# A change to a kernel

A Trainium2 kernel in raw Bass. Each change is traced through the code before it is run; then its result is given, and at the end why.

## The inputs

From the reference program:

~~~python
kernel_name = 'mk_hybrid_d1_jaxref_r8_b0eea7'
~~~

The reference program's inputs, by name, type and shape:

~~~text
L0_attn_a_x: float32 [4, 1024, 128]
L0_attn_a_Wv: float32 [128, 256]
L0_attn_a_bv: float32 [256]
L0_attn_a_Wg: float32 [128, 256]
L0_attn_a_bg: float32 [256]
L0_attn_a_Win: float32 [128, 128]
L0_attn_a_bin_: float32 [128]
L0_attn_a_Wout: float32 [256, 128]
L0_attn_a_bout: float32 [128]
L0_attn_a_g_qq: float32 [128]
L0_attn_a_b_qq: float32 [128]
L0_attn_a_g_qk: float32 [128]
L0_attn_a_b_qk: float32 [128]
L0_attn_a_g_lq: float32 [128]
L0_attn_a_b_lq: float32 [128]
L0_attn_a_g_lk: float32 [128]
L0_attn_a_b_lk: float32 [128]
L0_attn_b_q_w: float32 [16, 64, 128]
L0_attn_b_q_b: float32 [16, 1, 64]
L0_attn_b_k_w: float32 [16, 64, 128]
L0_attn_b_k_b: float32 [16, 1, 64]
L0_attn_b_v_w: float32 [16, 64, 128]
L0_attn_b_v_b: float32 [16, 1, 64]
L0_attn_b_l_w: float32 [128, 1024]
L0_attn_b_l_b: float32 [1, 128]
L0_ffn_Wr: float32 [128, 8]
L0_ffn_W1: float32 [8, 128, 512]
L0_ffn_b1: float32 [8, 512]
L0_ffn_W2: float32 [8, 512, 128]
L0_ffn_b2: float32 [8, 128]
~~~

## The kernel

This version passes the check below. Parts that the changes do not touch are left out, as marked.

~~~python
from contextlib import ExitStack
import concourse.bass as bass
from concourse import mybir
F32 = mybir.dt.float32
F32R = mybir.dt.float32r
BF16 = mybir.dt.bfloat16
U32 = mybir.dt.uint32
I32 = mybir.dt.int32
ALU = mybir.AluOpType
ACT = mybir.ActivationFunctionType
X_AXIS = mybir.AxisListType.X
P = 128
B = 4
S = 1024
T = S // P
# ... lines 16 to 19 left out
E = 8
CAP = int(S / E * 1.25)
HID = 512
HC = HID // P
SLOTS = E * CAP
ST = SLOTS // P
HEADS = 16
HD = 64
# ... lines 28 to 32 left out
def bass_hybrid(nc, x, wv, bv, wg, win, wout, bout, cols_a, wr, w1, b1, w2, b2, wqkv, bqk, bvv, wl, bl, out):
    with ExitStack() as keep:
        def sb(name, shape, dt=F32, stack=keep):
            return stack.enter_context(nc.sbuf_tensor(name, shape, dt))
        def sem(name):
            return keep.enter_context(nc.semaphore(name))
        bank = keep.enter_context(nc.psum_tensor("bank", [P, 8, HALF], F32))
        xres = sb("xres", [P, B * T, P])
        xhat = sb("xhat", [P, T, P])
        xhat_r = sb("xhat_r", [P, T, P])
        xT = sb("xT", [P, S])
        xT_r = sb("xT_r", [P, S])
# ... lines 45 to 58 left out
        before = sb("before", [P, P], BF16)
        ones = sb("ones", [P, P], BF16)
        rev = sb("rev", [P, E])
        rowbase = sb("rowbase", [P, B, E])
# ... lines 63 to 94 left out
        f_lg, f_pos, f_str, f_h, f_y, f_ytr = (sem(n) for n in ("f_lg", "f_pos", "f_str", "f_h", "f_y", "f_ytr"))
        f_sub, f_exp, f_m, f_idx = sem("f_sub"), sem("f_exp"), sem("f_m"), sem("f_idx")
        f_kept = sem("f_kept")
        f_xs, f_ha, f_ya, f_ys = (sem(n) for n in ("f_xs", "f_ha", "f_ya", "f_ys"))
# ... lines 99 to 105 left out
        c_ctx = [sem("c_ctx0"), sem("c_ctx1")]
        c_out, c_res = sem("c_out"), sem("c_res")
        m_xhat, m_tr, m_xT = (sem(n) for n in ("m_xhat", "m_tr", "m_xT"))
        g_full, g_free, g_xhat, g_exp, g_chosen, g_idx = (sem(n) for n in ("g_full", "g_free", "g_xhat", "g_exp", "g_chosen", "g_idx"))
        g_sc, g_ld, g_st, g_comb = (sem(n) for n in ("g_sc", "g_ld", "g_st", "g_comb"))
# ... lines 111 to 116 stand in the diff
            engine.wait_ge(s, value)
            engine.sem_inc(waits, 1)
        class Steps:
            def __init__(self, engine, s):
                self.engine, self.sem, self.n = engine, s, 0
            def wait(self):
                self.engine.wait_ge(self.sem, self.n)
            def done(self, ins):
                self.n = self.n + 1
                ins.then_inc(self.sem, 1)
            def then(self, ins):
                self.done(ins)
                self.wait()
        per_row = {
# ... lines 131 to 133 left out
            f_lg: 1, f_pos: 1, f_str: 3, f_h: E, f_y: E, f_ytr: 3, f_sub: 1, f_exp: 1, f_m: 1, f_idx: 1,
            f_xs: 3, f_ha: E, f_ya: E, f_ys: 3, f_ld: 16, f_st: 16, f_comb: 2 * T,
# ... lines 136 to 138 left out
        def shift_vector(v, step, c0, done, n=T):
            c = slice(c0, c0 + n)
            step.wait()
            nc.vector.scalar_tensor_tensor(out=shift[:, c], in0=meanvar[:, c, 0], scalar=-1.0, in1=rstd[:, c],
                                           op0=ALU.mult, op1=ALU.mult).then_inc(done, 1)
# ... lines 144 to 156 left out
        def xhat_scalar(c0, b, xh, half, done):
            for t in range(4 * half, 4 * half + 4):
                c = c0 + t
                ins = nc.scalar.activation(xh[:, t, :], row_of(b, t), ACT.Identity, bias=shift[:, c:c + 1], scale=rstd[:, c:c + 1])
            ins.then_inc(done, 1)
# ... lines 162 to 187 left out
        def bias_gpsimd(p, row):
            xb = xres[:, row * T:(row + 1) * T, :]
            p.wait_ge(la_xhat, 2 * (row + 1))
            nc.gpsimd.tensor_tensor(xb, xb, bout_sb[:].unsqueeze(1).to_broadcast([P, T, P]), ALU.add).then_inc(a_bias, 1)
        def xT_scalar(a, row, bk):
            for h in range(2):
                c = slice(h * HALF, (h + 1) * HALF)
                a.wait_ge(la_tr, 2 * row + h + 1)
                nc.scalar.activation(xT[:, c], bank[:, bk + h, :], ACT.Copy).then_inc(la_xT, 1)
                a.wait_ge(la_xT, 2 * row + h + 1)
                nc.scalar.activation(xT_hi[:, c], xT[:, c], ACT.Copy).then_inc(la_hi, 1)
        def xT_lo_vector(v, row):
            for h in range(2):
                c = slice(h * HALF, (h + 1) * HALF)
                v.wait_ge(la_hi, 2 * row + h + 1)
                nc.vector.tensor_tensor(xT_lo[:, c], xT[:, c], xT_hi[:, c].bitcast(F32), ALU.subtract).then_inc(la_lo, 1)
# ... lines 204 to 215 left out
        def route_turn_scalar(a, k, bk):
            for h in range(2):
                a.wait_ge(lf_tr, 2 * k + h + 1)
                nc.scalar.activation(xT_r[:, h * HALF:(h + 1) * HALF], bank[:, bk + h, :], ACT.Copy).then_inc(lf_xT, 1)
        def cols(i, n=P):
            return slice(i * n, (i + 1) * n)
# ... lines 222 to 224 left out
        lg, ex, pr, eq, key, pr2, tmp = (small(n) for n in ("lg", "ex", "pr", "eq", "key", "pr2", "tmp"))
        oh, oh_row, oh_kept = (sb(n, [P, 2, T, E], stack=stage_f) for n in ("oh", "oh_row", "oh_kept"))
        chosen = small("chosen", BF16)
        rowmat, keepmat = small("rowmat"), small("keepmat")
# ... lines 229 to 231 left out
        kept = sb("kept", [P, 2, T], stack=stage_f)
        wtok = sb("wtok", [P, 2, T], stack=stage_f)
        wtok_ring = sb("wtok_ring", [P, B, 2 * T], stack=stage_f)
        rowf = sb("rowf", [P, 2, T], stack=stage_f)
# ... lines 236 to 239 left out
        slots_sb = sb("slots_sb", [P, ST, P], stack=stage_f)
# ... lines 241 to 245 left out
        TR = [(2, 0, 4), (3, 4, 8), (4, 8, ST)]
        def over_e(t):
            return t.unsqueeze(2).to_broadcast([P, T, E])
# ... lines 249 to 253 left out
        def positions(pe, m, at):
# ... lines 255 to 259 left out
            for t in range(T - 1):
                ins = nc.tensor.matmul(pos[:, t + 1:T, :], ones[:], chosen[:, t:t + 1, :].to_broadcast([P, T - 1 - t, E]),
                                       start=False, stop=(t == T - 2))
            ins.then_inc(f_pos, 1)
        def slots_tensor(pe, m, src, places):
            pe.wait_ge(f_ld, 16 * (m + 1))
            for bk, lo, hi in places:
# ... lines 267 to 273 stand in the diff
                for c in range(HC):
                    ins = nc.tensor.matmul(bank[:, 2 + 2 * (e % 2) + c // 2, cols(c % 2, CAP)], w1_sb[:, e, cols(c)],
                                           xsT[:, cols(e, CAP)], start=True, stop=True)
                ins.then_inc(f_h, 1)
            def down(e):
                if e == 0 and residual:
                    pe.wait_ge(*residual)
                pe.wait_ge(f_ha, E * m + e + 1)
                if e >= 2:
                    pe.wait_ge(f_ya, E * m + e - 1)
                for c in range(HC):
                    ins = nc.tensor.matmul(bank[:, 6 + e % 2, 0:CAP], w2_sb[:, e, c, :], hT[:, e % 2, c, :],
                                           start=(c == 0), stop=(c == HC - 1))
                ins.then_inc(f_y, 1)
            pe.wait_ge(f_xs, 3 * m + 2)
            up(0)
            for e in range(1, E):
                if e == 1:
                    pe.wait_ge(f_xs, 3 * (m + 1))
                up(e)
                down(e - 1)
                beside(e)
# ... lines 296 to 302 stand in the diff
        def third_places_tensor(pe):
            def beside(e):
                if e == 1:
                    positions(pe, 3, POS_F)
            return beside
        def first_norm_tensor(pe):
            def beside(e):
# ... lines 310 to 316 left out
            return beside
        def first_norm_scalar(a):
            def beside(e):
                if e == E:
                    for h in range(2):
                        c = slice(h * HALF, (h + 1) * HALF)
                        a.wait_ge(m_tr, h + 1)
                        nc.scalar.activation(xT[:, c], bank[:, LN_MAIN + h, :], ACT.Copy).then_inc(m_xT, 1)
            return beside
        def probs_scalar(a, m):
            a.wait_ge(f_sub, m + 1)
            nc.scalar.activation(ex[:], lg[:], ACT.Exp).then_inc(f_exp, 1)
        def slots_scalar(a, m, places):
# ... lines 330 to 336 stand in the diff
                a.wait_ge(f_h, E * m + e + 1)
                for c in range(HC):
                    ins = nc.scalar.activation(hT[:, e % 2, c, :], bank[:, 2 + 2 * (e % 2) + c // 2, cols(c % 2, CAP)],
                                               ACT.Relu, bias=b1_sb[:, e * HC + c:e * HC + c + 1])
                ins.then_inc(f_ha, 1)
            def answer(e):
                a.wait_ge(f_y, E * m + e + 1)
                nc.scalar.activation(yT[:, cols(e, CAP)], bank[:, 6 + e % 2, 0:CAP], ACT.Identity,
                                     bias=b2_sb[:, e:e + 1]).then_inc(f_ya, 1)
            hidden(0)
            for e in range(1, E):
                hidden(e)
                answer(e - 1)
# ... lines 350 to 355 stand in the diff
                a.wait_ge(f_ytr, 3 * m + i + 1)
                nc.scalar.activation(slots_sb[:, lo:hi, :], bank[:, bk, 0:(hi - lo) * P].rearrange("p (t c) -> p t c", c=P),
                                     ACT.Copy).then_inc(f_ys, 1)
        def logits_vector(v, step, m, bk):
            v.wait_ge(f_lg, m + 1)
            logits = bank[:, bk, 0:T * E].rearrange("p (t e) -> p t e", e=E)
            step.then(nc.vector.tensor_reduce(nmax[:], logits, X_AXIS, ALU.max))
            nc.vector.tensor_tensor(lg[:], logits, over_e(nmax[:]), ALU.subtract).then_inc(f_sub, 1)
        def choose_vector(v, step, m):
# ... lines 365 to 367 left out
            step.then(nc.vector.tensor_reduce(rsum[:], ex[:], X_AXIS, ALU.add))
            step.then(nc.vector.reciprocal(rinv[:], rsum[:]))
            step.then(nc.vector.tensor_tensor(pr[:], ex[:], over_e(rinv[:]), ALU.mult))
            p_now = pr
            for k in range(2):
                step.then(nc.vector.tensor_reduce(ptop[:, k, :], p_now[:], X_AXIS, ALU.max))
                step.then(nc.vector.tensor_tensor(eq[:], p_now[:], over_e(ptop[:, k, :]), ALU.is_equal))
                step.then(nc.vector.tensor_tensor(key[:], eq[:], rev[:].unsqueeze(1).to_broadcast([P, T, E]), ALU.mult))
                step.then(nc.vector.tensor_reduce(rk[:], key[:], X_AXIS, ALU.max))
                step.then(nc.vector.tensor_tensor(oh[:, k], key[:], over_e(rk[:]), ALU.is_equal))
                if k == 0:
                    step.then(nc.vector.scalar_tensor_tensor(out=pr2[:], in0=oh[:, 0], scalar=-2.0, in1=pr[:],
                                                             op0=ALU.mult, op1=ALU.add))
                    p_now = pr2
            nc.vector.tensor_tensor(chosen[:], oh[:, 0], oh[:, 1], ALU.add).then_inc(f_m, 1)
        def over_experts_gpsimd(step, dst, src, n, op):
            a, b = halves_4[:, 0:n, :], halves_2[:, 0:n, :]
            step.then(nc.gpsimd.tensor_tensor(a, src[:, :, 0:4], src[:, :, 4:8], op))
            step.then(nc.gpsimd.tensor_tensor(b, a[:, :, 0:2], a[:, :, 2:4], op))
            step.then(nc.gpsimd.tensor_tensor(dst.unsqueeze(2), b[:, :, 0:1], b[:, :, 1:2], op))
        def kept_vector(v, step, m, at):
# ... lines 389 to 393 left out
            step.done(nc.vector.tensor_scalar(keepmat[:], pos, float(CAP), None, ALU.is_lt))
            nc.vector.tensor_scalar(tmp[:], pos, float(CAP - 1), None, ALU.min).then_inc(f_kept, 1)
        def place_gpsimd(p, step, m):
            b = m - 1
            p.wait_ge(f_kept, m)
            step.then(nc.gpsimd.tensor_tensor(rowmat[:], tmp[:], rowbase[:, b:b + 1, :].to_broadcast([P, T, E]), ALU.add))
            for k in range(2):
                step.done(nc.gpsimd.tensor_tensor(oh_row[:, k], oh[:, k], rowmat[:], ALU.mult))
                step.done(nc.gpsimd.tensor_tensor(oh_kept[:, k], oh[:, k], keepmat[:], ALU.mult))
            step.wait()
            over_experts_gpsimd(step, rowf[:].rearrange("p k t -> p (k t)"), oh_row[:].rearrange("p k t e -> p (k t) e"), 2 * T, ALU.add)
            over_experts_gpsimd(step, kept[:].rearrange("p k t -> p (k t)"), oh_kept[:].rearrange("p k t e -> p (k t) e"), 2 * T, ALU.add)
            step.done(nc.gpsimd.tensor_copy(row_ring[:, b, :], rowf[:].rearrange("p k t -> p (k t)")))
            step.done(nc.gpsimd.tensor_scalar(skip[:], kept[:], -SKIPPED, SKIPPED, ALU.mult, ALU.add))
            step.done(nc.gpsimd.tensor_tensor(wtok_ring[:, b, :], ptop[:].rearrange("p k t -> p (k t)"),
                                              kept[:].rearrange("p k t -> p (k t)"), ALU.mult))
            step.wait()
            step.then(nc.gpsimd.tensor_tensor(skip[:], rowf[:], skip[:], ALU.add))
# ... lines 412 to 414 left out
        def combine_tiles(v, step, m, b, k, tiles):
# ... lines 416 to 422 left out
            for t in tiles:
                xr = xres[:, bass.ds(b * T + t, 1), :].rearrange("p a c -> p (a c)")
                nc.vector.scalar_tensor_tensor(out=xr, in0=yg[:, k, t, :], scalar=wtok[:, k, t:t + 1], in1=xr,
                                               op0=ALU.mult, op1=ALU.add).then_inc(f_comb, 1)
# ... lines 427 to 480 left out
        def load_slots(sp, m, b):
            hold(sp, f_st, 16 * m)
            hold(sp, f_sc, 256 * m)
            sp.dma_start(slots_sb[:], xslots[bass.ds(b * SLOTS, SLOTS), :].rearrange("(i p) c -> p i c", p=P)).then_inc(f_ld, 16)
        def store_slots(sp, m, b):
            hold(sp, f_ys, 3 * (m + 1))
            sp.dma_start(yslots[bass.ds(b * SLOTS, SLOTS), :].rearrange("(i p) c -> p i c", p=P), slots_sb[:]).then_inc(f_st, 16)
        stage_a = ExitStack()
        xhat_r1 = sb("xhat_r1", [P, T, P], stack=stage_a)
        xT_hi, xT_lo = (sb(n, [P, S], F32R, stack=stage_a) for n in ("xT_hi", "xT_lo"))
# ... lines 491 to 498 left out
        base = sb("base", [P, S], stack=stage_a)
        qqT, qkT, lqT, lkT = (sb(n, [P, S], stack=stage_a) for n in ("qqT", "qkT", "lqT", "lkT"))
        gateT = sb("gateT", [P, EH, S], stack=stage_a)
        vact = sb("vact", [P, T, INNER], stack=stage_a)
        lk = sb("lk", [P, T, P], stack=stage_a)
        relu_m = sb("relu_m", [P, S], stack=stage_a)
        attnT = sb("attnT", [P, S], stack=stage_a)
# ... lines 506 to 509 left out
        def a_tensor(pe, row, route=None, places=None, turn=False, slots=None):
# ... lines 511 to 518 left out
            if places is not None:
                positions(pe, places + 1, POS_A)
                pe.wait_ge(f_kept, places + 1)
# ... lines 522 to 584 left out
            if slots is not None:
                pe.wait_ge(a_state, 7 * (r + 1))
                pe.wait_ge(a_gated, 4 * r + 2)
                slots_tensor(pe, slots, slots_sb, TR)
# ... lines 589 to 595 left out
        def a_scalar(a, row, route=None, turn=False):
# ... lines 597 to 606 left out
            nc.scalar.activation(lqT[:], base[:], ACT.Identity, bias=ca[:, 8:9], scale=ca[:, 7:8]).then_inc(a_lq, 1)
# ... lines 608 to 610 left out
            for h in range(2):
                a.wait_ge(a_lktr, 2 * r + h + 1)
                nc.scalar.activation(lk[:, 4 * h:4 * h + 4, :], bank[:, 4 + h, :].rearrange("p (t c) -> p t c", c=P),
                                     ACT.Copy).then_inc(a_lkt, 1)
# ... lines 615 to 627 left out
        def a_residual_vector(v, row):
            r = row + 1
            v.wait_ge(a_bias, row + 1)
            for h in range(2):
                v.wait_ge(a_out, 2 * r + h + 1)
                xr = xres[:, row * T + 4 * h:row * T + 4 * h + 4, :]
                nc.vector.tensor_tensor(xr, bank[:, 6 + h, :].rearrange("p (t c) -> p t c", c=P), xr, ALU.add).then_inc(a_res, 1)
            hold(v, a_res, 2 * r + 2)
        def a_vector(v, step, row, route=None, places=None):
# ... lines 637 to 647 left out
            for dst, c in ((lkT, 9), (qkT, 5), (qqT, 3)):
                nc.vector.tensor_scalar(dst[:], base[:], ca[:, c:c + 1], ca[:, c + 1:c + 2], ALU.mult, ALU.add).then_inc(a_feat, 1)
            for k in range(4):
                v.wait_ge(a_vproj, 4 * r + k + 1)
                nc.vector.tensor_tensor(vact[:, 2 * k:2 * k + 2, :], bank[:, V_BANK[k], :].rearrange("p (t c) -> p t c", c=INNER),
                                        bv_sb[:].unsqueeze(1).to_broadcast([P, 2, INNER]), ALU.add).then_inc(a_vbias, 1)
# ... lines 654 to 658 left out
            for h in range(2):
                v.wait_ge(a_sq, 2 * r + h + 1)
                nc.vector.scalar_tensor_tensor(
                    out=relu_m[:, cols(h, HALF)].rearrange("p (t c) -> p t c", c=P),
                    in0=bank[:, 2 + h, :].rearrange("p (t c) -> p t c", c=P), scalar=0.0,
                    in1=m_quad[:].unsqueeze(1).to_broadcast([P, 4, P]), op0=ALU.max, op1=ALU.mult).then_inc(a_u, 1)
            for h in range(2):
                v.wait_ge(a_sl, 2 * r + h + 1)
                step.done(nc.vector.tensor_tensor(
                    attnT[:, cols(h, HALF)].rearrange("p (t c) -> p t c", c=P),
                    bank[:, h, :].rearrange("p (t c) -> p t c", c=P),
                    m_lin[:].unsqueeze(1).to_broadcast([P, 4, P]), ALU.mult))
            step.wait()
            for h in range(2):
                v.wait_ge(a_usq, 2 * r + h + 1)
                nc.vector.tensor_tensor(attnT[:, cols(h, HALF)], relu_m[:, cols(h, HALF)], attnT[:, cols(h, HALF)],
                                        ALU.add).then_inc(a_at, 1)
            for t in range(1, T):
# ... lines 677 to 680 left out
                else:
                    v.wait_ge(a_state, 7 * r + t - 1)
                    nc.vector.tensor_tensor(state[:, t, :], kv, state[:, t - 1, :], ALU.add).then_inc(a_state, 1)
            for e in range(EH):
# ... lines 685 to 688 left out
                for h in range(2):
                    v.wait_ge(a_o, 4 * r + 2 * e + h + 1)
                    nc.vector.tensor_tensor(gateT[:, e, cols(h, HALF)], bank[:, (2 if e == 0 else 0) + h, :],
                                            gateT[:, e, cols(h, HALF)], ALU.mult).then_inc(a_gated, 1)
# ... lines 693 to 704 left out
        qst = [sb(f"q{i}", [P, S], stack=stage_c) for i in range(2)]
        kst = [sb(f"k{i}", [P, S], stack=stage_c) for i in range(2)]
        kst2 = [sb(f"ks{i}", [P, S], stack=stage_c) for i in range(2)]
        vst = [sb(f"v{i}", [P, T, P], stack=stage_c) for i in range(2)]
        prob = [[sb(f"prob{i}{h}", [P, S], stack=stage_c) for h in range(2)] for i in range(3)]
# ... lines 710 to 714 left out
        ctxT = [sb(f"ctxT{i}", [P, S], stack=stage_c) for i in range(2)]
        xTs = [xT, sb("xT1", [P, S], stack=stage_c)]
# ... lines 717 to 725 left out
        def chunks_of(b):
            out = {13: ("xr", 0), 14: ("xr", 1), 15: ("lg", 0), 19: ("pos", 0)}
# ... lines 728 to 731 left out
            for i in range(3):
                out[33 + i] = ("slots", i)
                out[60 + i] = ("answers", i)
# ... lines 735 to 806 left out
        def out_vector(v, pi, n, src):
# ... lines 808 to 811 left out
            xr = xres[:, b * T + 4 * n:b * T + 4 * n + 4, :]
            xr = xr.rearrange("p (b t) c -> p b t c", b=2)
            nc.vector.tensor_tensor(xr, src.rearrange("p b (t c) -> p b t c", c=P), xr, ALU.add).then_inc(c_res, 1)
        def qk_evac(a, pi, k, src):
# ... lines 816 to 820 left out
            c, scale = ((2, 1.0), (2, 1.0), (0, HD ** -0.5), (1, HD ** -0.5))[k]
            nc.scalar.activation(dst, src, ACT.Identity, bias=bqk_sb[:, row, c:c + 1], scale=scale).then_inc(c_hi, 1)
        def v_evac(v, pi, k, src):
            v.wait_ge(c_proj, 6 * pi + k + 1)
            nc.vector.tensor_tensor(vst[pi % 2][:, 4 * (k - 4):4 * (k - 3), :].rearrange("p (b t) c -> p b t c", b=2),
                                    src.rearrange("p b (t c) -> p b t c", c=P),
                                    bvv_sb[:, pi % PAIRS, :].unsqueeze(1).unsqueeze(1).to_broadcast([P, 2, 2, P]), ALU.add).then_inc(c_pev, 1)
# ... lines 828 to 878 left out
        def scale_v(v, step, g):
# ... lines 880 to 884 left out
            nc.vector.tensor_tensor(vsc[s][:].rearrange("p (h c) -> p h c", c=HD),
                                    vst[pi % 2][:, j, :].rearrange("p (h c) -> p h c", c=HD),
                                    zinv[:, 2 * s:2 * s + 2].unsqueeze(2).to_broadcast([P, 2, HD]), ALU.mult).then_inc(c_vs, 1)
# ... lines 888 to 892 left out
        def ctx_high_scalar(a, pi):
# ... lines 894 to 896 left out
            nc.scalar.activation(ctxT[pi % 2][:, cols(1, HALF)], bank[:, CX[1], :], ACT.Copy).then_inc(c_ctx[1], 1)
# ... lines 898 to 932 left out
        def turned(bk, lo, hi, src, r):
            for t in range(lo, hi):
                for c in range(2):
                    ins = nc.tensor.matmul(bank[rows(c), bk, cols(2 * t + r, HD)], src(t)[rows(r), rows(c)], ident[rows(r), rows(r)],
                                           start=True, stop=True)
            return ins
        def chunk_piece(pe, g, r, first, q):
# ... lines 940 to 943 left out
            if kind == "xr":
                ins = turned(bk, 2 * q, 2 * q + 2, lambda t: xhat_r[:, 4 * i + t, :], r)
            elif kind == "ln":
                ins = turned(bk, 2 * q, 2 * q + 2, lambda t: xhat[:, 4 * i + t, :], r)
            elif kind == "slots":
                count = TR[i][2] - TR[i][1]
                ins = turned(bk, q * count // 2, (q + 1) * count // 2, lambda t: slots_sb[:, TR[i][1] + t, :], r)
            elif kind == "answers":
                count = TR[i][2] - TR[i][1]
                ins = turned(bk, q * count // 2, (q + 1) * count // 2, lambda t: yT[:, cols(TR[i][1] + t)], r)
# ... lines 954 to 958 left out
            elif kind == "pos":
# ... lines 960 to 964 left out
                for t in (range(3) if q == 0 else range(3, T - 1)):
                    for c in range(2):
                        ins = nc.tensor.matmul(pos[rows(c), t + 1:T, :], ones[rows(r), rows(c)],
                                               chosen[rows(r), t:t + 1, :].to_broadcast([HD, T - 1 - t, E]),
# ... lines 969 to 980 left out
        def chunk_scalar(a, g):
# ... lines 982 to 991 left out
            if kind == "xr":
                nc.scalar.activation(xT_r[:, cols(i, HALF)], src, ACT.Copy).then_inc(g_free, 1)
            elif kind == "ln":
                nc.scalar.activation(xTs[(b + 1) % 2][:, cols(i, HALF)], src, ACT.Copy).then_inc(g_free, 1)
            elif kind == "slots":
                lo, hi = TR[i][1:]
                nc.scalar.activation(xsT[:, lo * P:hi * P], src[:, 0:(hi - lo) * P], ACT.Copy).then_inc(g_free, 1)
            elif kind == "answers":
                lo, hi = TR[i][1:]
                nc.scalar.activation(slots_sb[:, lo:hi, :], src[:, 0:(hi - lo) * P].rearrange("p (t c) -> p t c", c=P),
                                     ACT.Copy).then_inc(g_free, 1)
# ... lines 1003 to 1010 left out
        def row_of(b, t):
            return xres[:, b * T + t, :]
        def stats_vector(v, step, c0, b, tiles):
            for t in tiles:
                step.done(nc.vector.bn_stats(stats[:, c0 + t, :], row_of(b, t)))
        def aggr_vector(v, step, c0):
            step.wait()
            for t in range(T):
                ins = nc.vector.bn_aggr(meanvar[:, c0 + t, :], stats[:, c0 + t, :])
            step.done(ins)
        def newton_vector(v, step, c0, rounds, first, n=T):
            c = slice(c0, c0 + n)
            y, z = rstd[:, c], newton[:, c]
            step.wait()
            if first:
                step.then(nc.vector.tensor_scalar(varp[:, c], meanvar[:, c, 1], EPS, None, ALU.add))
                step.done(nc.vector.tensor_scalar(half_var[:, c], varp[:, c], -0.5, None, ALU.mult))
                step.then(nc.vector.tensor_scalar(z.bitcast(I32), varp[:, c].bitcast(I32), 1, None, ALU.arith_shift_right))
                step.then(nc.vector.tensor_tensor(y.bitcast(I32), magic[:, c], z.bitcast(I32), ALU.subtract))
            for _ in range(rounds):
                step.then(nc.vector.tensor_tensor(z, y, y, ALU.mult))
                step.then(nc.vector.tensor_tensor(z, z, half_var[:, c], ALU.mult))
                step.then(nc.vector.scalar_tensor_tensor(out=y, in0=z, scalar=1.5, in1=y, op0=ALU.add, op1=ALU.mult))
        def xhat_vector(v, c0, b, xh, half, done):
            for t in range(4 * half, 4 * half + 4):
                c = c0 + t
                ins = nc.vector.tensor_scalar(xh[:, t, :], row_of(b, t), meanvar[:, c, 0:1], rstd[:, c:c + 1], ALU.subtract, ALU.mult)
            ins.then_inc(done, 1)
        def c_norm_vector(v, step, b, piece):
# ... lines 1040 to 1054 left out
            else:
                xb = xres[:, b * T:(b + 1) * T, :]
                v.wait_ge(m_xhat, 2 * (b + 1))
                step.done(nc.vector.tensor_tensor(xb, xb, bl_sb[:].unsqueeze(1).to_broadcast([P, T, P]), ALU.add))
# ... lines 1059 to 1076 left out
        def f_route_vector(v, step, b, piece):
# ... lines 1078 to 1080 left out
            def best(k, p_now):
                step.then(nc.vector.tensor_reduce(ptop[:, k, :], p_now[:], X_AXIS, ALU.max))
                step.then(nc.vector.tensor_tensor(eq[:], p_now[:], over_e(ptop[:, k, :]), ALU.is_equal))
                step.then(nc.vector.tensor_tensor(key[:], eq[:], rev[:].unsqueeze(1).to_broadcast([P, T, E]), ALU.mult))
                step.then(nc.vector.tensor_reduce(rk[:], key[:], X_AXIS, ALU.max))
                step.then(nc.vector.tensor_tensor(oh[:, k], key[:], over_e(rk[:]), ALU.is_equal))
            if piece == 0:
                v.wait_ge(g_full, n_lg + 1)
                step.then(nc.vector.tensor_reduce(nmax[:], logits, X_AXIS, ALU.max))
                nc.vector.tensor_tensor(lg[:], logits, over_e(nmax[:]), ALU.subtract).then_inc(g_free, 1)
            elif piece == 1:
                v.wait_ge(g_exp, b + 1)
                step.then(nc.vector.tensor_reduce(rsum[:], ex[:], X_AXIS, ALU.add))
                step.then(nc.vector.reciprocal(rinv[:], rsum[:]))
                step.then(nc.vector.tensor_tensor(pr[:], ex[:], over_e(rinv[:]), ALU.mult))
                best(0, pr)
            elif piece == 2:
                step.then(nc.vector.scalar_tensor_tensor(out=pr2[:], in0=oh[:, 0], scalar=-2.0, in1=pr[:],
                                                         op0=ALU.mult, op1=ALU.add))
                best(1, pr2)
                nc.vector.tensor_tensor(chosen[:], oh[:, 0], oh[:, 1], ALU.add).then_inc(g_chosen, 1)
            elif piece == 3:
                v.wait_ge(g_full, n_pos + 1)
                step.done(nc.vector.tensor_scalar(keepmat[:], logits, float(CAP), None, ALU.is_lt))
                nc.vector.tensor_scalar(tmp[:], logits, float(CAP - 1), None, ALU.min).then_inc(g_free, 1)
                v.wait_ge(g_free, n_pos + 1)
                step.then(nc.vector.tensor_tensor(rowmat[:], tmp[:], rowbase[:, fb:fb + 1, :].to_broadcast([P, T, E]), ALU.add))
                step.done(nc.vector.tensor_tensor(oh_row[:], oh[:], rowmat[:].unsqueeze(1).to_broadcast([P, 2, T, E]), ALU.mult))
                step.then(nc.vector.tensor_tensor(oh_kept[:], oh[:], keepmat[:].unsqueeze(1).to_broadcast([P, 2, T, E]), ALU.mult))
            else:
                step.done(nc.vector.tensor_reduce(rowf[:], oh_row[:], X_AXIS, ALU.add))
                step.then(nc.vector.tensor_reduce(kept[:], oh_kept[:], X_AXIS, ALU.add))
                step.done(nc.vector.tensor_copy(row_ring[:, fb, :], rowf[:].rearrange("p k t -> p (k t)")))
                step.then(nc.vector.tensor_scalar(skip[:], kept[:], -SKIPPED, SKIPPED, ALU.mult, ALU.add))
                step.done(nc.vector.tensor_tensor(wtok_ring[:, fb, :], ptop[:].rearrange("p k t -> p (k t)"),
                                                  kept[:].rearrange("p k t -> p (k t)"), ALU.mult))
                nc.vector.tensor_tensor(row_s[:], rowf[:], skip[:], ALU.add).then_inc(g_idx, 1)
        def f_combine_vector(v, step, b, k, tiles):
            fb = (b - 2) % B
            v.wait_ge(g_ga[k], 16 * T * b)
            if k == 0:
                step.wait()
            else:
                v.wait_ge(g_comb, 2 * T * (b - 1) + T)
            for t in tiles:
                c = k * T + t
                nc.vector.scalar_tensor_tensor(out=row_of(fb, t), in0=yg[:, k, t, :], scalar=wtok_ring[:, fb, c:c + 1], in1=row_of(fb, t),
                                               op0=ALU.mult, op1=ALU.add).then_inc(g_comb, 1)
        def first_combine_vector(v, step, fb, k, tiles):
            v.wait_ge(*((f_ga[k], 16 * T * 2) if fb == 1 else (f_gb[k], 16 * T)))
            if k == 0:
                step.wait()
# ... lines 1133 to 1135 left out
            for t in tiles:
                c = k * T + t
                nc.vector.scalar_tensor_tensor(out=row_of(fb, t), in0=src[:, k, t, :], scalar=wtok_ring[:, fb, c:c + 1], in1=row_of(fb, t),
                                               op0=ALU.mult, op1=ALU.add).then_inc(f_comb, 1)
        COMBINE = {5: (0, 0, 4), 6: (0, 4, 8), 14: (1, 0, 4), 15: (1, 4, 8)}
        COMBINE_0 = {5: (1, 0, 0, 4), 6: (1, 0, 4, 8), 14: (1, 1, 0, 4), 15: (1, 1, 4, 8),
                     31: (2, 0, 0, 4), 32: (2, 0, 4, 8), 33: (2, 1, 0, 4), 34: (2, 1, 4, 8)}
        def side_vector(v, step, g):
            b, s = g // STEPS, g % STEPS
            if b == 0 and s in COMBINE_0:
                fb, k, lo, hi = COMBINE_0[s]
                first_combine_vector(v, step, fb, k, range(lo, hi))
            if b > 0 and s in COMBINE:
                k, lo, hi = COMBINE[s]
                f_combine_vector(v, step, b, k, range(lo, hi))
# ... lines 1151 to 1160 left out
        def c_tensor(pe):
            for k in range(6):
                if k == 3:
                    pe.wait_ge(f_ys, 3 * B)
# ... lines 1165 to 1258 left out
            slots_tensor(pe, B, slots_sb, TR[:2] + [(0, *TR[2][1:])])
# ... lines 1260 to 1279 left out
        def c_vector(v, step):
            v.wait_ge(load_c, 48)
            bq = bqk_sb[:, :, 0:2]
            nc.vector.tensor_scalar(bq, bq, HD ** -0.5, None, ALU.mult).then_inc(c_bias, 1)
# ... lines 1284 to 1313 left out
        def store_out(sp, b):
            sp.dma_start(out[b * S:(b + 1) * S, :].rearrange("(t p) c -> p t c", p=P),
                         xres[:, b * T:(b + 1) * T, :]).then_inc(stored, 16)
        def c_sync(sp):
            k_swap(sp, 0)
            for g in range(LAST + 1):
# ... lines 1320 to 1324 left out
                if s == 31:
# ... lines 1326 to 1330 left out
                    sp.dma_start(slots_sb[:], xslots[slots, :].rearrange("(i p) c -> p i c", p=P)).then_inc(g_ld if b < B - 1 else f_ld, 16)
                if s == 63 and b < B - 1:
                    hold(sp, g_free, chunk_at(b, 62) + 1)
                    sp.dma_start(yslots[slots, :].rearrange("(i p) c -> p i c", p=P), slots_sb[:]).then_inc(g_st, 16)
# ... lines 1335 to 1339 left out
        def first_gathers(p):
            for fb, dst, done, g0 in ((1, yg, f_ga, 1), (2, yg2, f_gb, 9)):
                hold(p, f_comb, 2 * T * 2)
                hold(p, f_st, 16 * (fb + 2))
                for k in range(2):
                    for t in range(T):
# ... lines 1346 to 1348 left out
                        nc.gpsimd.indirect_dma_start(out=dst[:, k, t, :], out_offset=None, in_=yslots[:, :],
                                                     in_offset=bass.IndirectOffsetOnAxis(ap=row_ring[:, fb, c:c + 1], axis=0),
                                                     bounds_check=B * SLOTS - 1, oob_is_err=False).then_inc(done[k], 16)
# ... lines 1352 to 1381 left out
                c_gather(p, b + 1, range(2))
            c_scatter(p, B - 1)
        stage_c.close()
        stage_t = ExitStack()
# ... lines 1386 to 1392 stand in the diff
        xh_hi, xh_lo = (sb(n, [P, T, P], F32R, stack=stage_t) for n in ("xh_hi", "xh_lo"))
        kept_e, place = (sb(n, [P, T, E], stack=stage_t) for n in ("kept_e", "place"))
        SPREAD = [(0, 0, 4), (1, 4, 8), (5, 8, ST)]
        def split_last(p, step):
            hold(p, lf_xhat, 2 * B)
            for h in range(2):
                t = slice(4 * h, 4 * h + 4)
                nc.gpsimd.tensor_copy(xh_hi[:, t, :], xhat_r[:, t, :]).then_inc(t_hi, 1)
                p.wait_ge(t_hi, h + 1)
                nc.gpsimd.tensor_tensor(xh_lo[:, t, :], xhat_r[:, t, :], xh_hi[:, t, :].bitcast(F32), ALU.subtract).then_inc(t_lo, 1)
            for k in range(2):
# ... lines 1404 to 1418 stand in the diff
            p.wait_ge(g_sc, 256 * B)
            nc.gpsimd.tensor_copy(row_s[:], skip[:]).then_inc(f_idx, 1)
            hold(p, f_idx, B + 1)
            for k in range(2):
# ... lines 1423 to 1426 left out
        def spread_vector(v, step, m, b):
            v.wait_ge(f_pos, m + 1)
            pos = bank[:, 1, 0:T * E].rearrange("p (t e) -> p t e", e=E)
            step.done(nc.vector.tensor_scalar(keepmat[:], pos, float(CAP), None, ALU.is_lt))
            nc.vector.tensor_scalar(tmp[:], pos, float(CAP - 1), None, ALU.min).then_inc(f_kept, 1)
            step.then(nc.vector.tensor_tensor(key[:], oh[:, 0], oh[:, 1], ALU.add))
# ... lines 1433 to 1470 stand in the diff
                pe.wait_ge(t_oh, t + 1)
                for bk, lo, hi in SPREAD:
                    for part in (xh_hi, xh_lo):
                        ins = nc.tensor.matmul(bank[:, bk, 0:(hi - lo) * P], part[:, t, :],
                                               oh_t[t][:, lo * P:hi * P],
# ... lines 1476 to 1478 left out
        def last_norm_tensor(pe):
            def beside(e):
# ... lines 1481 to 1485 left out
            return beside
        def last_norm_scalar(a):
            def beside(e):
# ... lines 1489 to 1492 left out
            return beside
        stage_t.close()
        block = keep.enter_context(nc.Block())
        @block.sync
        def _(sp):
            xv = x.rearrange("(t p) c -> p t c", p=P)
            sp.dma_start(xres[:, 0:T, :], xv[:, 0:T, :]).then_inc(load_x0, 16)
# ... lines 1500 to 1504 left out
            sp.dma_start(xres[:, T:, :], xv[:, T:, :]).then_inc(load_x, 16)
# ... lines 1506 to 1524 left out
            store_slots(sp, 2, 1)
            store_slots(sp, 3, 2)
            c_sync(sp)
            store_slots(sp, B, B - 2)
# ... lines 1529 to 1535 stand in the diff
            hold(sp, g_comb, 2 * T * B)
            store_out(sp, B - 2)
            sp.wait_ge(stored, 16 * (B + 1))
        @block.gpsimd
        def _(p):
            step = Steps(p, pool_step)
            nc.gpsimd.memset(magic[:], 0x5f3759df).then_inc(magic_set, 1)
            step.done(nc.gpsimd.memset(xhat_r[:], 0.0))
            step.done(nc.gpsimd.memset(ident[:], 1.0))
            step.done(nc.gpsimd.memset(before[:], 1.0))
            step.done(nc.gpsimd.memset(ones[:], 1.0))
            step.done(nc.gpsimd.memset(m_quad[:], 0.0))
            step.done(nc.gpsimd.memset(m_lin[:], 0.0))
            step.done(nc.gpsimd.iota(rev[:], [[-1, E]], base=E, channel_multiplier=0, allow_small_or_imprecise_dtypes=True))
            step.done(nc.gpsimd.iota(slot_no[:], [[1, CAP]], base=1, channel_multiplier=0, allow_small_or_imprecise_dtypes=True))
            step.done(nc.gpsimd.iota(rowbase[:], [[SLOTS, B], [CAP, E]], base=0, channel_multiplier=0,
                                     allow_small_or_imprecise_dtypes=True))
            step.wait()
            step.then(nc.gpsimd.affine_select(out=ident[:], in_=ident[:], compare_op=ALU.is_equal, fill=0.0, base=0,
# ... lines 1555 to 1569 left out
            for slots, i in [(d, i) for d in (xslots, yslots) for i in range(B * ST // T)]:
                nc.gpsimd.dma_start(slots[i * S:(i + 1) * S, :].rearrange("(t p) c -> p t c", p=P), xhat_r[:]).then_inc(zeroed, 16)
# ... lines 1572 to 1594 left out
        def _(a):
# ... lines 1596 to 1603 left out
            slots_scalar(a, 1, TR)
            experts_scalar(a, 1, lambda e: None)
            slots_scalar(a, 2, SPREAD)
            experts_scalar(a, 2, lambda e: None, 16 * 2)
            slots_scalar(a, 3, SPREAD)
            experts_scalar(a, 3, first_norm_scalar(a), 16 * 3)
            c_scalar(a)
# ... lines 1611 to 1617 stand in the diff
            v.wait_ge(load_x0, 16)
            step = Steps(v, dve_step)
            stats_vector(v, step, N_MAIN[0], 0, range(T))
            aggr_vector(v, step, N_MAIN[0])
            newton_vector(v, step, N_MAIN[0], NEWTON, True)
# ... lines 1623 to 1627 left out
            nc.vector.tensor_tensor(wa_lo[:], wa_sb[:], wa_hi[:].bitcast(F32), ALU.subtract).then_inc(a_split, 1)
# ... lines 1629 to 1634 left out
            v.wait_ge(la_tr, 2 * B)
            for piece in range(7):
                c_norm_vector(v, step, 0, piece)
            c_vector(v, step)
            last_norm_vector(v, step)
# ... lines 1640 to 1648 stand in the diff
            pe.wait_ge(consts, 1)
            a_turn_tensor(pe, 0, LN_MAIN)
            pe.wait_ge(a_split, 1)
            a_tensor(pe, 0, turn=True)
# ... lines 1653 to 1657 left out
            experts_tensor(pe, 1, third_places_tensor(pe), (a_res, 10))
            pe.wait_ge(f_kept, 3)
            slots_tensor(pe, 2, slots2, SPREAD)
            experts_tensor(pe, 2, lambda e: None)
            slots_tensor(pe, 3, slots3, SPREAD)
            experts_tensor(pe, 3, first_norm_tensor(pe))
# ... lines 1664 to 1671 stand in the diff
    import concourse.bacc as bacc
    from concourse.bass_utils import run_bass_kernel_spmd
    def get(name):
        return np.asarray(inputs["L0_" + name])
# ... lines 1676 to 1686 left out
    arrays = {
        "x": attn("x").reshape(B * S, P), "wv": attn("Wv"), "bv": attn("bv"), "wg": attn("Wg"), "win": attn("Win"),
# ... lines 1689 to 1696 left out
    result = nc.dram_tensor("out_x", (B * S, P), F32, kind="ExternalOutput").ap()
    bass_hybrid(nc, **args, out=result)
    r = run_bass_kernel_spmd(nc, [{"in_" + n: a for n, a in arrays.items()}], core_ids=[0])
    return r.results[0]["out_x"].reshape(B, S, P)
~~~

## The check

Each version is built for the chip and then run in the instruction-level simulator with its race detector on. The run must end, and the outputs must be finite and agree with the reference within bounds. A version can fail by a data race, a semaphore race, a deadlock, NaN or inf, wrong values, a read of memory that it has not written, or a refusal by the build. The simulator fills memory that was never written with NaN and refuses most reads of bytes that still belong to an earlier tile.

## Change 1, to the kernel above

~~~diff
--- before.py
+++ after.py
@@ -111,6 +111,7 @@
         g_ga = [sem("g_ga0"), sem("g_ga1")]
         t_hi, t_lo, t_oh = sem("t_hi"), sem("t_lo"), sem("t_oh")
         t_own, t_ld, t_w, t_sum, t_res = (sem(n) for n in ("t_own", "t_ld", "t_w", "t_sum", "t_res"))
+        t_rows, t_ahi, t_alo = sem("t_rows"), sem("t_ahi"), sem("t_alo")
         stored = sem("stored")
         waits = sem("waits")
         def hold(engine, s, value):
@@ -267,7 +268,7 @@
                 for i in range(lo, hi):
                     ins = nc.tensor.transpose(bank[:, bk, cols(i - lo)], src[:, i, :], ident[:])
                 ins.then_inc(f_str, 1)
-        def experts_tensor(pe, m, beside, residual=None):
+        def experts_tensor(pe, m, beside, residual=None, turned=TR):
             def up(e):
                 if e >= 2:
                     pe.wait_ge(f_ha, E * m + e - 1)
@@ -296,7 +297,7 @@
             down(E - 1)
             beside(E)
             pe.wait_ge(f_ya, E * (m + 1))
-            for bk, lo, hi in TR:
+            for bk, lo, hi in turned:
                 for i in range(lo, hi):
                     ins = nc.tensor.transpose(bank[:, bk, cols(i - lo)], yT[:, cols(i)], ident[:])
                 ins.then_inc(f_ytr, 1)
@@ -330,7 +331,7 @@
             for i, (bk, lo, hi) in enumerate(places):
                 a.wait_ge(f_str, 3 * m + i + 1)
                 nc.scalar.activation(xsT[:, lo * P:hi * P], bank[:, bk, 0:(hi - lo) * P], ACT.Copy).then_inc(f_xs, 1)
-        def experts_scalar(a, m, beside, kept_st=None):
+        def experts_scalar(a, m, beside, kept_st=None, turned=None):
             def hidden(e):
                 if e >= 2:
                     a.wait_ge(f_y, E * m + e - 1)
@@ -350,6 +351,8 @@
                 beside(e)
             answer(E - 1)
             beside(E)
+            if turned:
+                return turned(a, m)
             if kept_st:
                 a.wait_ge(f_st, kept_st)
             for i, (bk, lo, hi) in enumerate(TR):
@@ -1386,7 +1389,8 @@
         stage_p = ExitStack()
         oh_t = [sb(f"oh{t}", [P, SLOTS], F32R, stack=stage_p) for t in range(T)]
         stage_p.close()
-        answer_w = sb("answer_w", [P, ST, S], stack=stage_t)
+        owns = sb("owns", [P, ST, S], F32R, stack=stage_t)
+        answers = sb("answers", [P, ST, 2 * P], F32R, stack=stage_t)
         owner = sb("owner", [P, 2, T, 2], stack=stage_t)
         slot_owner = sb("slot_owner", [P, ST, 2], stack=stage_t)
         token_no = sb("token_no", [P, S], stack=stage_t)
@@ -1404,15 +1408,7 @@
                 step.done(nc.gpsimd.iota(owner[:, k, :, 0], [[P, T]], base=0, channel_multiplier=1, allow_small_or_imprecise_dtypes=True))
             nc.gpsimd.iota(token_no[:], [[1, S]], base=0, channel_multiplier=0, allow_small_or_imprecise_dtypes=True).then_inc(t_hi, 1)
         def owners_gpsimd(p, step):
-            b = B - 1
-            p.wait_ge(f_kept, B)
-            step.then(nc.gpsimd.tensor_tensor(rowmat[:], tmp[:], rowbase[:, b:b + 1, :].to_broadcast([P, T, E]), ALU.add))
-            for k in range(2):
-                step.done(nc.gpsimd.tensor_tensor(oh_row[:, k], oh[:, k], rowmat[:], ALU.mult))
-                step.done(nc.gpsimd.tensor_tensor(oh_kept[:, k], oh[:, k], keepmat[:], ALU.mult))
-            step.wait()
-            over_experts_gpsimd(step, rowf[:].rearrange("p k t -> p (k t)"), oh_row[:].rearrange("p k t e -> p (k t) e"), 2 * T, ALU.add)
-            over_experts_gpsimd(step, kept[:].rearrange("p k t -> p (k t)"), oh_kept[:].rearrange("p k t e -> p (k t) e"), 2 * T, ALU.add)
+            p.wait_ge(t_rows, 2)
             step.done(nc.gpsimd.tensor_scalar(skip[:], kept[:], -SKIPPED, SKIPPED, ALU.mult, ALU.add))
             step.then(nc.gpsimd.tensor_tensor(owner[:, :, :, 1], ptop[:], kept[:], ALU.mult))
             step.then(nc.gpsimd.tensor_tensor(skip[:], rowf[:], skip[:], ALU.add))
@@ -1433,38 +1429,58 @@
             step.then(nc.vector.tensor_tensor(kept_e[:], keepmat[:], key[:], ALU.mult))
             v.wait_ge(f_kept, B)
             step.then(nc.vector.scalar_tensor_tensor(out=place[:], in0=tmp[:], scalar=1.0, in1=kept_e[:], op0=ALU.add, op1=ALU.mult))
+            step.then(nc.vector.tensor_tensor(rowmat[:], tmp[:], rowbase[:, b:b + 1, :].to_broadcast([P, T, E]), ALU.add))
+            step.done(nc.vector.tensor_tensor(oh_row[:], oh[:], rowmat[:].unsqueeze(1).to_broadcast([P, 2, T, E]), ALU.mult))
+            step.then(nc.vector.tensor_tensor(oh_kept[:], oh[:], keepmat[:].unsqueeze(1).to_broadcast([P, 2, T, E]), ALU.mult))
+            nc.vector.tensor_reduce(rowf[:], oh_row[:], X_AXIS, ALU.add).then_inc(t_rows, 1)
+            nc.vector.tensor_reduce(kept[:], oh_kept[:], X_AXIS, ALU.add).then_inc(t_rows, 1)
             for t in range(T):
                 nc.vector.tensor_tensor(oh_t[t].rearrange("p (e c) -> p e c", c=CAP), slot_no[:].unsqueeze(1).to_broadcast([P, E, CAP]),
                                         place[:, t, :].unsqueeze(2).to_broadcast([P, E, CAP]), ALU.is_equal).then_inc(t_oh, 1)
-        def weights_vector(v, m):
+        def owners_vector(v, m):
             v.wait_ge(f_str, 3 * (m + 1))
             v.wait_ge(t_hi, 3)
             v.wait_ge(t_ld, 16)
             for i in range(ST):
-                nc.vector.tensor_scalar(answer_w[:, i, :], token_no[:], slot_owner[:, i, 0:1], slot_owner[:, i, 1:2],
-                                        ALU.is_equal, ALU.mult).then_inc(t_w, 1)
-        def answers_tensor(pe, m):
+                nc.vector.tensor_scalar(owns[:, i, :], token_no[:], slot_owner[:, i, 0:1], None, ALU.is_equal).then_inc(t_w, 1)
+        TR_LAST = [(2, 0, 2), (3, 2, 4), (4, 4, 7), (5, 7, ST)]
+        def answers_scalar(a, m):
+            a.wait_ge(t_ld, 16)
+            for n, (bk, lo, hi) in enumerate(TR_LAST):
+                a.wait_ge(f_ytr, 3 * m + n + 1)
+                for i in range(lo, hi):
+                    nc.scalar.activation(answers[:, i, 0:P], bank[:, bk, cols(i - lo)], ACT.Copy, scale=slot_owner[:, i, 1:2]).then_inc(t_ahi, 1)
+        def answers_vector(v):
+            for bk, lo, hi in TR_LAST:
+                v.wait_ge(t_ahi, hi)
+                for i in range(lo, hi):
+                    nc.vector.scalar_tensor_tensor(out=answers[:, i, P:2 * P], in0=bank[:, bk, cols(i - lo)], scalar=slot_owner[:, i, 1:2],
+                                                   in1=answers[:, i, 0:P].bitcast(F32), op0=ALU.mult, op1=ALU.subtract).then_inc(t_alo, 1)
+        ANSWERS = (0, 1, 6, 7)
+        def answers_tensor(pe):
             def product(i, t):
-                return nc.tensor.matmul(bank[:, t // 4, cols(t % 4)], answer_w[:, i, cols(t)], slots_sb[:, i, :],
-                                        start=(i == 0 and t % 4 == 0), stop=(i == ST - 1 and t % 4 == 3))
-            for n, (bk, lo, hi) in enumerate(TR[:2]):
-                pe.wait_ge(f_ys, 3 * m + n + 1)
-                for i in range(lo, hi):
-                    pe.wait_ge(t_w, i + 1)
-                    for t in range(T):
-                        product(i, t)
-            pe.wait_ge(f_ys, 3 * (m + 1))
+                return nc.tensor.matmul(bank[:, ANSWERS[t // 2], cols(t % 2, 2 * P)], owns[:, i, cols(t)], answers[:, i, :],
+                                        start=(i == 0 and t % 2 == 0), stop=(i == ST - 1 and t % 2 == 1))
+            for i in range(ST - 2):
+                pe.wait_ge(t_w, i + 1)
+                pe.wait_ge(t_alo, i + 1)
+                for t in range(T):
+                    product(i, t)
             pe.wait_ge(t_w, ST)
+            pe.wait_ge(t_alo, ST)
             for t in range(T):
-                for i in range(TR[2][1], ST):
+                for i in range(ST - 2, ST):
                     ins = product(i, t)
                 if t % 4 == 3:
                     ins.then_inc(t_sum, 1)
-        def answers_vector(v):
+        def sums_vector(v):
             for h in range(2):
                 v.wait_ge(t_sum, h + 1)
-                xr = xres[:, (B - 1) * T + 4 * h:(B - 1) * T + 4 * h + 4, :]
-                nc.vector.tensor_tensor(xr, bank[:, h, :].rearrange("p (t c) -> p t c", c=P), xr, ALU.add).then_inc(t_res, 1)
+                xr = xres[:, (B - 1) * T + 4 * h:(B - 1) * T + 4 * h + 4, :].rearrange("p (b t) c -> p b t c", t=2)
+                both = bank[:, 6 * h:6 * h + 2, :].rearrange("p b (t k c) -> p b t k c", t=2, k=2)
+                nc.vector.tensor_tensor(xr, both[:, :, :, 0, :], xr, ALU.add).then_inc(t_res, 1)
+                v.wait_ge(t_res, 2 * h + 1)
+                nc.vector.tensor_tensor(xr, both[:, :, :, 1, :], xr, ALU.add).then_inc(t_res, 1)
         def spread_tensor(pe, m):
             pe.wait_ge(t_lo, 2)
             for t in range(T):
@@ -1529,7 +1545,7 @@
             hold(sp, t_own, 256)
             sp.dma_start(slot_owner[:], owners[(B - 1) * SLOTS:B * SLOTS, :].rearrange("(i p) c -> p i c", p=P)).then_inc(t_ld, 16)
             for h in range(2):
-                hold(sp, t_res, h + 1)
+                hold(sp, t_res, 2 * (h + 1))
                 r = slice((B - 1) * S + h * HALF, (B - 1) * S + (h + 1) * HALF)
                 sp.dma_start(out[r, :].rearrange("(t p) c -> p t c", p=P),
                              xres[:, (B - 1) * T + 4 * h:(B - 1) * T + 4 * h + 4, :]).then_inc(stored, 16)
@@ -1611,7 +1627,7 @@
             slots_scalar(a, B, TR[:2] + [(0, *TR[2][1:])])
             experts_scalar(a, B, last_norm_scalar(a))
             slots_scalar(a, B + 1, SPREAD)
-            experts_scalar(a, B + 1, lambda e: None, 16 * (B + 1))
+            experts_scalar(a, B + 1, lambda e: None, turned=answers_scalar)
         @block.vector
         def _(v):
             v.wait_ge(magic_set, 1)
@@ -1640,9 +1656,10 @@
             logits_vector(v, step, B, LN_ROUTE)
             choose_vector(v, step, B)
             spread_vector(v, step, B, B - 1)
-            weights_vector(v, B + 1)
+            owners_vector(v, B + 1)
+            answers_vector(v)
             f_combine_vector(v, step, B, 0, range(T))
-            answers_vector(v)
+            sums_vector(v)
             f_combine_vector(v, step, B, 1, range(T))
         @block.tensor
         def _(pe):
@@ -1664,8 +1681,8 @@
             c_tensor(pe)
             experts_tensor(pe, B, last_norm_tensor(pe), (c_res, 2 * NPAIRS))
             spread_tensor(pe, B)
-            experts_tensor(pe, B + 1, lambda e: None)
-            answers_tensor(pe, B + 1)
+            experts_tensor(pe, B + 1, lambda e: None, turned=TR_LAST)
+            answers_tensor(pe)
 ZEROED = 16 * (2 * (B * ST // T) + 1)
 def kernel(**inputs):
     import numpy as np
~~~

### Trace

1. Hunks in order.
   - Three semaphores are added: t_rows, t_ahi, t_alo.
   - `experts_tensor` and `experts_scalar` each gain a `turned` argument.
   - `answer_w` becomes `owns` [P,10,1024] F32R, and `answers` [P,10,256] F32R is new.
   - `owners_gpsimd` loses its products and sums and waits on t_rows; `spread_vector` gains them.
   - `weights_vector` becomes `owners_vector`. `answers_scalar` is new, `answers_vector` has a new body, its old adds of the sums become `sums_vector`, and `answers_tensor` is rewritten over banks 0, 1, 6, 7.
   - The output hold becomes `2 * (h + 1)`. The call sites follow.

2. Space and overlay. ST = 1280/128 = 10. `owns` takes 40960 bytes per partition, as `answer_w` did, and as eight `oh_t` of 1280 words do. `answers` adds 10240. The printed stage_t is then 40960 + 10240 + 128 + 80 + 4096 + 8192 + 512 = 64208 bytes. The printed stage_c tiles (q, k, ks, v, six prob, ctxT, xT1) already hold 17 × 4096 = 69632 and are closed first, so the peak does not rise.

3. Does shifting `owner`, `token_no`, `xh_hi`, `xh_lo`, `kept_e` and `place` by 10 KiB put them on stage_c bytes still in use? `split_last` begins with `hold(p, lf_xhat, 2 * B)`, and its copies and iotas follow. That xhat belongs to the last row after its attention residual, hence after c_res, the output matmuls that read ctxT, and the probabilities and projections before them. `kept_e` and `place` are written by the vector engine only after the routing from that xhat. The full lf_xhat chain is in left-out lines; the printed dependence is on the last row's data. No early write is visible.

4. `owns` lies over `oh_t`. `owners_vector(v, B + 1)` waits `f_str` at 3 × 6 = 18, which the spread matmuls reading `oh_t` bring about; `slots_scalar` for m = 5 uses counts 16 to 18. It also waits t_hi 3 for `token_no` and t_ld 16 for `slot_owner`. Closed by `v.wait_ge(f_str, 3 * (m + 1))`.

5. Moved routing products. `place` uses `step.then`, so `tmp` and `keepmat` are complete. `rowmat` is `then`; `oh_row` is `done`; `oh_kept` is `then`, whose wait counts both. The Trainium skill says program order alone does not make a Vector read-after-write safe; here each such read has a semaphore wait before it. The reductions give [P,2,8] from [P,2,8,8], the shapes `f_route_vector` already uses. Each increments t_rows, and `p.wait_ge(t_rows, 2)` needs both. The removed gpsimd wait on f_kept covered `tmp` and `keepmat`, no longer read there; `ptop` precedes t_rows on the vector side through step waits. `b` is the argument B − 1, so the rowbase row is the old one.

6. Could that wait close a cycle? The vector reaches t_rows after f_pos and before t_oh; nothing from `owners_gpsimd` is needed for that. Then gpsimd scatters owners, sync waits t_own 256 and loads `slot_owner`, and t_ld frees vector and scalar. The tensor engine's m = 5 expert loop needs only scalar counts. No loop back is found.

7. Turned answers. The tensor engine waits f_ya 48, so every bank 6/7 result is evacuated, and the f_ha waits in `down` cover banks 2–5. Transposes fill bank 2 with tiles 0–1, bank 3 with 2–3, bank 4 with 4–6, bank 5 with 7–9, at most 384 columns. f_ytr starts at 15 for m = 5; the scalar waits 16, 17, 18, 19 and four increments occur. The constant 3*m still fits because no later m follows.

8. What about counts that no longer happen? f_ys stops at 15 for m = 4. The printed waits are `store_slots(sp, B, B - 2)` at 15 and `3 * B` in `c_tensor`. The old wait at 18 has gone with the old `answers_tensor`, and f_st's `kept_st` guarded a slots_sb write that is skipped by `return turned(a, m)`.

9. PSUM conflicts between scalar and vector. For bank 2 the scalar reads after f_ytr 16 and makes t_ahi 1, 2; the vector enters after `v.wait_ge(t_ahi, hi)` with hi = 2. For bank 4 it waits 7; for bank 5 it waits 10. Thus scalar has left each bank before vector enters. The tensor engine is by then on a later transposed bank or on 0, 1, 6, 7. The collision the Trainium skill describes for two engines in one bank and quadrant cannot arise here.

10. Operands. The activation takes a PSUM input, an SBUF [P,1] scale, and writes F32R, as the existing hi copies do. `scalar_tensor_tensor` has only one PSUM tensor input; in1 is the SBUF hi part, complete by t_ahi. Both matmul operands are F32R; stationary is 128 columns, moving 256, output 256 fp32 words in one bank.

11. Does the shared bank lose a partial sum? At i = 0, t = 0 starts bank 0 at columns 0–255, clearing the whole bank's bits; t = 1 without start overwrites columns 256–511. t = 2 starts bank 1, t = 4 bank 6, t = 6 bank 7. At i = 5 nothing starts, so all add. The last loop runs i = 8, 9 for each t; t_sum rises at t = 3 (banks 0, 1 complete) and t = 7 (6, 7). Matmuls complete in program order, as the skill states. `t_alo` and `t_w` at i + 1, then at 10, cover every operand read. Earlier uses of banks 0 and 1 are evacuated before `up(0)` through f_xs.

12. Values. hi = round(w·y), lo = w·y − hi, `owns` is 0 or 1, so the two halves sum to w·y for the token. An empty slot, assuming the zeroed owners table whose fill is left out, names token 0 with weight 0; its y is finite, since xs is zero there and biases apply, so it adds 0.

13. Sums. For h = 1, `bank[:, 6:8, :]` splits into t = 2, k = 2, c = 128; tile 4 + 2b + t matches ANSWERS[2 + b], columns 256t. xr has the same [P,2,2,128] shape. The second add waits t_res 2h + 1, so xr is complete; the store holds 2 and 4. `f_combine_vector` for B touches row 2, not row 3.

14. Weighing. No fault is found. The riskiest access is the vector read of banks 2–5 just behind scalar, closed by `v.wait_ge(t_ahi, hi)`; what remains open is the overlay on unseen stage_c lines, which the lf_xhat hold should order. The forecast is a pass.

Verdict before the run: it passes the check (chance of passing: 87 in 100).

### Result

The version passed the check. It also gave the right result on a Trainium2 chip.

## Why change 1 passed

A near version failed with a data race:

~~~text
PsumBankConflict: PSUM bank conflict (core 0): DVE READ(bank) and the earlier Activation READ(bank) both use PSUM bank 2, partitions 0-31, and nothing orders them: the earlier instruction is Activation instruction #1197 and engine DVE is only synchronized with Activation instructions through #1194.
Prior Instruction I-4016 : ACT Activation out=[dt.float32r@answers_set+768:[[2560, 128], [1, 128]]] in=[dt.float32@bank_set+1408:[[4096, 128], [1, 128]], 0, dt.float32@slot_owner_set+7:[[20, 128], [1, 1]], 0] func=ActivationFunctionType.Copy  update:S[t_ahi]++1
[cut]
~~~

From that version to this one:

~~~diff
--- before.py
+++ after.py
@@ -269,5 +269,5 @@
                     ins = nc.tensor.transpose(bank[:, bk, cols(i - lo)], src[:, i, :], ident[:])
                 ins.then_inc(f_str, 1)
-        def experts_tensor(pe, m, beside, residual=None):
+        def experts_tensor(pe, m, beside, residual=None, turned=TR):
             def up(e):
                 if e >= 2:
@@ -298,5 +298,5 @@
             beside(E)
             pe.wait_ge(f_ya, E * (m + 1))
-            for bk, lo, hi in TR:
+            for bk, lo, hi in turned:
                 for i in range(lo, hi):
                     ins = nc.tensor.transpose(bank[:, bk, cols(i - lo)], yT[:, cols(i)], ident[:])
@@ -1444,14 +1444,15 @@
             for i in range(ST):
                 nc.vector.tensor_scalar(owns[:, i, :], token_no[:], slot_owner[:, i, 0:1], None, ALU.is_equal).then_inc(t_w, 1)
+        TR_LAST = [(2, 0, 2), (3, 2, 4), (4, 4, 7), (5, 7, ST)]
         def answers_scalar(a, m):
             a.wait_ge(t_ld, 16)
-            for n, (bk, lo, hi) in enumerate(TR):
+            for n, (bk, lo, hi) in enumerate(TR_LAST):
                 a.wait_ge(f_ytr, 3 * m + n + 1)
                 for i in range(lo, hi):
                     nc.scalar.activation(answers[:, i, 0:P], bank[:, bk, cols(i - lo)], ACT.Copy, scale=slot_owner[:, i, 1:2]).then_inc(t_ahi, 1)
         def answers_vector(v):
-            for bk, lo, hi in TR:
+            for bk, lo, hi in TR_LAST:
+                v.wait_ge(t_ahi, hi)
                 for i in range(lo, hi):
-                    v.wait_ge(t_ahi, i + 1)
                     nc.vector.scalar_tensor_tensor(out=answers[:, i, P:2 * P], in0=bank[:, bk, cols(i - lo)], scalar=slot_owner[:, i, 1:2],
                                                    in1=answers[:, i, 0:P].bitcast(F32), op0=ALU.mult, op1=ALU.subtract).then_inc(t_alo, 1)
@@ -1681,5 +1682,5 @@
             experts_tensor(pe, B, last_norm_tensor(pe), (c_res, 2 * NPAIRS))
             spread_tensor(pe, B)
-            experts_tensor(pe, B + 1, lambda e: None)
+            experts_tensor(pe, B + 1, lambda e: None, turned=TR_LAST)
             answers_tensor(pe)
 ZEROED = 16 * (2 * (B * ST // T) + 1)
~~~

The most exposed access is the vector engine's read of banks 2 to 5 just after the scalar engine has read them. `answers_scalar` and `answers_vector` both read `bank[:, bk, cols(i - lo)]`, one for the high part and one for the low part. Two reads change no stored value, but reads that collide in PSUM can return wrong data. The deciding rule is the Trainium skill's PSUM page: two engines in one bank and quadrant collide, ScalarE read against VectorE read included, even on disjoint columns. The message applies the same rule.

The near version waited `v.wait_ge(t_ahi, i + 1)` inside the tile loop over `TR`, whose first group puts tiles 0 to 3 in bank 2. That orders each tile's data but not the bank. The earlier instruction #1197 reads `bank_set+1408`, which is 1024 + 384, and writes `answers_set+768`, which is 3 × 256: tile 3. The vector engine was synchronized only through #1194, likely tile 0, so the read is likely its tile 0 read; the vector instruction itself is cut.

This version waits `v.wait_ge(t_ahi, hi)` once per group, before its first read. For bank 2 hi is 2, then 4, 7 and 10, so the scalar engine has finished the whole bank. That wait closes the race; `TR_LAST` only spreads the ten tiles over four banks in place of three. `TR` with the `hi` wait was not run.

The trace in hindsight. The forecast was right. Step 9 decided it: it checked the bank rather than the tile and closed it with `v.wait_ge(t_ahi, hi)`, the very line the near version lacked. No step's conclusion is false, though step 8's list of printed f_ys waits leaves out `store_slots(sp, 2, 1)` at 9 and `store_slots(sp, 3, 2)` at 12, both below 15.

Step 3 rested on left-out lines for the lf_xhat chain, and step 12 on the left-out fill of the owners table; step 12 also took the rounding of the two F32R halves without a printed rule. The pass settles in the simulator the overlay doubt kept open in step 14 and shows the values within the check's bounds. The separate chip run gave the right result too.

To carry over. When a change makes ScalarE and VectorE both read tiles packed in one PSUM bank, check that the semaphore wait covers the other engine's last access to the whole bank and quadrant, not only the tile about to be read.
